# A change to a kernel

A Trainium2 kernel in Tile for eight cores. Each change is traced through the code before it is run; then its result is given, and at the end why.

## The inputs

From the reference program:

~~~python
kernel_name = 'mk_flamingo_gated_d1_seqx_r2_4d1db9'
~~~

The reference program's inputs, by name, type and shape, before any split over the cores:

~~~text
x: bfloat16 [8, 512, 512]
ctx_1024: bfloat16 [8, 512, 512]
g_xattn: bfloat16 [1]
g_ffn: bfloat16 [1]
L0_xattn_Wq: bfloat16 [512, 512]
L0_xattn_bq: bfloat16 [512]
L0_xattn_Wk: bfloat16 [512, 512]
L0_xattn_bk: bfloat16 [512]
L0_xattn_Wv: bfloat16 [512, 512]
L0_xattn_bv: bfloat16 [512]
L0_xattn_Wo: bfloat16 [512, 512]
L0_xattn_bo: bfloat16 [512]
L0_ffn_Wr: bfloat16 [512, 8]
L0_ffn_br: bfloat16 [8]
L0_ffn_W1: bfloat16 [8, 512, 2048]
L0_ffn_b1: bfloat16 [8, 2048]
L0_ffn_W2: bfloat16 [8, 2048, 512]
L0_ffn_b2: bfloat16 [8, 512]
~~~

## The kernel

This version passes the check below. Parts that the changes do not touch are left out, as marked.

~~~python
import math
import numpy as np
import concourse.bass as bass
from concourse import mybir
from concourse.masks import make_identity
from concourse.libnrt import ArmIdentity, PhysicalAddress, get_dma_mask_from_physical
F32 = mybir.dt.float32
BF = mybir.dt.bfloat16
U32 = mybir.dt.uint32
I32 = mybir.dt.int32
ACT = mybir.ActivationFunctionType
ALU = mybir.AluOpType
AX = mybir.AxisListType
GROUPS = [list(range(8))]
ARMS = 512
CAP = 615
SLOTS = 640
NKEY = 32
KBITS = (5, 10, 15, 20, 24)
ROUNDS = len(KBITS)
BIG = 1.0e6
SAFE = 60.0 * 60.0 * 32.0
def input_shard_spec():
    s = ("core_a", "core_b", "hbm")
    return {
        "x": (s, None, None),
        "ctx_1024": (s, None, None),
        "L0_ffn_W1": (s, None, None),
        "L0_ffn_b1": (s, None),
        "L0_ffn_W2": (s, None, None),
        "L0_ffn_b2": (s, None),
    }
# ... lines 33 to 35 left out
    at = 0
    def add(name, a):
        nonlocal at
        a = np.asarray(a, np.float32)
        if a.ndim == 1:
            a = np.broadcast_to(a[None, :], (128, a.shape[0]))
        parts.append(a)
        cols[name] = (at, at + a.shape[1])
        at += a.shape[1]
# ... lines 45 to 56 left out
def kernel(tc, ins, outs):
    nc = tc.nc
    V, S, G, T = nc.vector, nc.scalar, nc.gpsimd, nc.tensor
# ... lines 60 to 63 left out
    with contextlib.ExitStack() as es:
        sb = es.enter_context(tc.sbuf_pool(name="sb", bufs=1))
        wk = es.enter_context(tc.sbuf_pool(name="wk", bufs=3))
        dr = es.enter_context(tc.tile_pool(name="dr", bufs=1, space=bass.MemoryType.DRAM))
        pa_cm = tc.sbuf_pool(name="pa", bufs=1)
        pa = pa_cm.__enter__()
        pa_cm2 = tc.sbuf_pool(name="wkP", bufs=12)
        wkP = pa_cm2.__enter__()
        psS = es.enter_context(tc.psum_pool(name="psS", bufs=2))
        psO = es.enter_context(tc.psum_pool(name="psO", bufs=2))
        psG = es.enter_context(tc.psum_pool(name="psG", bufs=2))
        pid = nc.sync.partition_id()
        es.enter_context(tc.manual_schedule())
        x_sb = pa.tile([128, 4, 512], BF, name="x_sb")
        xv = ins["x"][0].rearrange("(t p) d -> p t d", p=128)
        wT = {nm: pa.tile([128, 4, 512], BF, name="T_" + nm) for nm in ("Wk", "ctx", "Wq", "Wv", "Wo")}
        src = {"Wk": ins["L0_xattn_Wk"][:, :], "ctx": ins["ctx_1024"][0], "Wq": ins["L0_xattn_Wq"][:, :],
               "Wv": ins["L0_xattn_Wv"][:, :], "Wo": ins["L0_xattn_Wo"][:, :]}
        def load_T(nm, lo=0, hi=512):
            nc.sync.dma_start_transpose(out=wT[nm][:, :, lo:hi], in_=src[nm][lo:hi, :])
        brow = sb.tile([24, 128], BF, name="brow")
        g2 = sb.tile([128, 2], BF, name="g2")
        bv_b = pa.tile([128, 512], BF, name="bv_b")
        bo_b = pa.tile([128, 512], BF, name="bo_b")
        br_b = sb.tile([128, 8], BF, name="br_b")
        wr = sb.tile([128, 4, 8], BF, name="wr")
        b2r = sb.tile([128, 512], BF, name="b2r")
        wsink2 = sb.tile([128, 8], F32, name="wsink2")
        ct = sb.tile([128, ctab.shape[1]], F32, name="ct")
        w1 = sb.tile([128, 4, 2048], BF, name="w1")
        w2 = sb.tile([128, 16, 512], BF, name="w2")
# ... lines 95 to 114 left out
        def C(name):
            a, b = ccol[name]
            return ct[:, a:b]
        ones_bf = sb.tile([128, 128], BF, name="ones_bf")
        V.memset(ones_bf[:], 1.0)
        warm = pa.tile([128, 512], BF, name="warm")
        V.memset(warm[:], 0.0)
        nhalf = sb.tile([128, 8], F32, name="nhalf")
        G.memset(nhalf[:], -0.5)
        ident = sb.tile([128, 128], BF, name="ident")
        make_identity(nc, ident[:])
        identf = pa.tile([128, 128], F32, name="identf")
        G.tensor_copy(identf[:], ident[:])
        ej = pa.tile([128, 4, 32], BF, name="ej")
# ... lines 129 to 131 left out
        tg = sb.tile([128, 2], F32, name="tg")
        S.activation(tg[:], nhalf[:, 0:2], ACT.Tanh)
        pw = psO.tile([128, 512], F32, name="po")
        def spin(n):
            for i in range(n):
                T.matmul(pw[:], lhsT=ones_bf[:], rhs=warm[:], start=True, stop=True)
        spin(12)
        bias = sb.tile([128, 24], F32, name="bias")
        pb = psG.tile([128, 4, 128], BF, name="pg")
        T.transpose(pb[:, 0, 0:24], brow[:], ident[0:24, 0:24])
        S.copy(bias[:], pb[:, 0, 0:24])
        def transpose4(src_, dst, cp):
            pt = psG.tile([128, 4, 128], BF, name="pg")
            for dc in range(4):
                T.transpose(pt[:, dc, :], src_[:, dc * 128:(dc + 1) * 128], ident[:])
            cp(dst, pt[:])
        def ln_stats(src_):
            st = wk.tile([128, 6], F32, name="st")
            mv = wk.tile([128, 4], F32, name="mv")
            V.bn_stats(st[:], src_)
            V.bn_aggr(mv[:, 0:2], st[:])
            V.tensor_scalar(out=mv[:, 2:3], in0=mv[:, 1:2], scalar1=1e-5, scalar2=None, op0=ALU.add)
            G.tensor_tensor(out=mv[:, 3:4], in0=mv[:, 2:3], in1=nhalf[:, 0:1], op=ALU.pow)
            return mv
        def ln_apply(src_, dst, mv):
            V.tensor_scalar(out=dst, in0=src_, scalar1=mv[:, 0:1], scalar2=mv[:, 3:4], op0=ALU.subtract, op1=ALU.mult)
        xn = pa.tile([128, 4, 512], BF, name="xn")
        xnT = pa.tile([128, 4, 512], BF, name="xnT")
        QT = pa.tile([128, 4, 512], BF, name="QT")
        KT = pa.tile([128, 4, 512], BF, name="KT")
        Vt = pa.tile([128, 4, 512], BF, name="Vt")
        sqK = pa.tile([128, 4, 512], BF, name="sqK")
        sqQ = pa.tile([128, 4, 512], BF, name="sqQ")
        xb = pa.tile([128, 4, 512], F32, name="xb")
        tbo = pa.tile([128, 512], F32, name="tbo")
        OT = pa.tile([128, 4, 512], BF, name="OT")
        x2 = sb.tile([128, 4, 512], F32, name="x2")
        xn2 = sb.tile([128, 4, 512], BF, name="xn2")
        logits = sb.tile([128, 4, 8], F32, name="logits")
        gsend = sb.tile([128, 8, 4], F32, name="gsend")
        oh1 = sb.tile([128, 4, 8], F32, name="oh1")
        oh2 = sb.tile([128, 4, 8], F32, name="oh2")
        ppool = pa
        scale = 1.0 / math.sqrt(32.0)
        def proj_T(dst, w, rhs, j, bcol, eng, lo=0, hi=512):
            pq = psG.tile([128, 512], F32, name="pg")
            for dc in range(4):
                T.matmul(pq[:, 0:hi - lo], lhsT=w[:, dc, j * 128:(j + 1) * 128], rhs=rhs[:, dc, lo:hi], start=(dc == 0), stop=(dc == 3))
            if eng == "act":
                S.activation(dst[:, j, lo:hi], pq[:, 0:hi - lo], ACT.Identity, bias=bias[:, bcol:bcol + 1], scale=1.0)
            else:
                V.tensor_scalar(out=dst[:, j, lo:hi], in0=pq[:, 0:hi - lo], scalar1=bias[:, bcol:bcol + 1], scalar2=None, op0=ALU.add)
        def K(j, eng="dve"):
            proj_T(KT, wT["Wk"], wT["ctx"], j, 4 + j, eng)
            G.tensor_tensor(out=sqK[:, j], in0=KT[:, j], in1=KT[:, j], op=ALU.mult)
        def Q(j, qc, eng="dve"):
            proj_T(QT, wT["Wq"], xnT, j, j, eng, qc * 256, qc * 256 + 256)
            if qc == 1:
                G.tensor_tensor(out=sqQ[:, j], in0=QT[:, j], in1=QT[:, j], op=ALU.mult)
        def proj_V(kt):
            pv_ = psG.tile([128, 512], F32, name="pg")
            for dc in range(4):
                T.matmul(pv_[:], lhsT=wT["ctx"][:, dc, kt * 128:(kt + 1) * 128], rhs=wT["Wv"][:, dc, :], start=(dc == 0), stop=(dc == 3))
            V.tensor_tensor(out=Vt[:, kt, :], in0=pv_[:], in1=bv_b[:], op=ALU.add)
        units = [(qc, j, kh, pr) for qc in range(2) for j in range(4) for kh in range(2) for pr in range(2)]
        def scores(u):
            qc, j, kh, pr = u
            ps = psS.tile([128, 2, 512], F32, name="ps")
            for kl in range(2):
                kt = kh * 2 + kl
                for i in range(2):
                    r = 32 * (2 * pr + i)
                    T.matmul(ps[:, i, kl * 256:(kl + 1) * 256], lhsT=KT[r:r + 32, j, kt * 128:(kt + 1) * 128],
                             rhs=QT[r:r + 32, j, qc * 256:(qc + 1) * 256], start=True, stop=True, tile_position=(r, 0))
            return ps
        def expo(ps):
            P = wkP.tile([128, 2, 512], BF, name="P")
            S.activation(P[:], ps[:], ACT.Exp, scale=scale)
            return P
        os_t = {}
        Ou = pa.tile([128, 4, 256], F32, name="Ou")
        Ssb = pa.tile([128, 256], F32, name="Ssb")
        Rq = pa.tile([128, 2, 4, 4], F32, name="Rq")
        Rw = pa.tile([128, 2, 4, 4, 32], F32, name="Rw")
        def pv(qc, j, kh, Ps):
            if kh == 0 and j == 0 and qc == 0:
                os_t[1] = psO.tile([128, 2, 256], F32, name="po")
            if kh == 0 and (j % 2 == 0 or qc == 1):
                os_t[0] = psO.tile([128, 2, 256], F32, name="po")
            os_ = os_t[0]
            sm_ = os_t[1][:, 0, :] if qc == 0 else os_[:, 1, :]
            o_ = os_[:, j % 2, :] if qc == 0 else os_[:, 0, :]
            for kl in range(2):
                kt = kh * 2 + kl
                first = kt == 0
                last = kt == 3
                for h in range(4):
                    T.matmul(o_[32 * h:32 * h + 32, :], lhsT=Vt[:, kt, (4 * j + h) * 32:(4 * j + h + 1) * 32],
                             rhs=Ps[h // 2][:, h % 2, kl * 256:(kl + 1) * 256],
                             start=(first and (j % 2 == 0 or qc == 1)), stop=last, tile_position=(0, 32 * h), skip_group_check=True)
                for h in range(4):
                    T.matmul(sm_[32 * h:32 * h + 32, :], lhsT=(ej[:, j, :] if qc == 0 else ones_bf[:, 0:32]),
                             rhs=Ps[h // 2][:, h % 2, kl * 256:(kl + 1) * 256],
                             start=(first and j == 0 and qc == 0), stop=(last and (j == 3 or qc == 1)), tile_position=(0, 32 * h), skip_group_check=True)
            if kh == 1 and qc == 0:
                V.tensor_copy(Ou[:, j, :], o_)
                if j == 3:
                    V.tensor_copy(Ssb[:], sm_)
            if kh == 1 and qc == 1:
                rc = wk.tile([128, 256], F32, name="rc")
                for c0, c1 in (((0, 256),) if j < 3 else ((0, 128), (128, 256))):
                    V.reciprocal(rc[:, c0:c1], sm_[:, c0:c1])
                    V.tensor_tensor(out=OT[:, j, 256 + c0:256 + c1], in0=o_[:, c0:c1], in1=rc[:, c0:c1], op=ALU.mult)
        def norm_T(qc, big):
            pt = psG.tile([128, 2, 128], F32, name="pg")
            for t in range(2):
                T.transpose(pt[:, t, :], Ssb[:, t * 128:(t + 1) * 128], identf[:])
            V.reciprocal(Rq[:].rearrange("p t j h -> p t h j"), pt[:].rearrange("p t (h c) -> p t h c", c=32)[:, :, :, 0:4])
            big(Rw[:, 0], Rq[:, 0].unsqueeze(3).to_broadcast([128, 4, 4, 32]))
            big(Rw[:, 1], Rq[:, 1].unsqueeze(3).to_broadcast([128, 4, 4, 32]))
        def norm_R(qc, j0):
            pr_ = psG.tile([128, 2, 256], F32, name="pg")
            for jj in range(2):
                for t in range(2):
                    T.matmul(pr_[:, jj, t * 128:(t + 1) * 128], lhsT=Rw[:, t, j0 + jj].rearrange("p h c -> p (h c)"), rhs=identf[:],
                             start=True, stop=True)
            V.tensor_tensor(out=OT[:, j0:j0 + 2, qc * 256:(qc + 1) * 256], in0=pr_[:], in1=Ou[:, j0:j0 + 2, :], op=ALU.mult)
        tails = {}
        def tail_A(tt):
            py = psG.tile([128, 512], F32, name="pg")
            for j in range(4):
                T.matmul(py[:], lhsT=OT[:, j, tt * 128:(tt + 1) * 128], rhs=wT["Wo"][:, j, :], start=(j == 0), stop=(j == 3))
            V.scalar_tensor_tensor(out=x2[:, tt], in0=py[:], scalar=tg[:, 0:1], in1=xb[:, tt], op0=ALU.mult, op1=ALU.add)
            tails[tt] = ln_stats(x2[:, tt])
        def tail_N(tt):
            ln_apply(x2[:, tt], xn2[:, tt], tails[tt])
        def tail_B(tt, cp):
            xT = wk.tile([128, 4, 128], BF, name="xT")
            transpose4(xn2[:, tt], xT[:], cp)
            tails[tt] = xT
        def tail_C(tt):
            xT = tails[tt]
            pl = psG.tile([128, 8], F32, name="pg")
            for dc in range(4):
                T.matmul(pl[:], lhsT=xT[:, dc, :], rhs=wr[:, dc, :], start=(dc == 0), stop=(dc == 3))
            V.tensor_tensor(out=logits[:, tt, :], in0=pl[:], in1=br_b[:], op=ALU.add)
        def gate(t0, t1):
            n = t1 - t0
            srt = wk.tile([128, 4, 8], F32, name="srt")
            ids = wk.tile([128, 4, 8], U32, name="ids")
            idf = wk.tile([128, 4, 8], F32, name="idf")
            ex = wk.tile([128, 4, 8], F32, name="ex")
            sm = wk.tile([128, 4], F32, name="sm")
            for tt in range(t0, t1):
                V.max(out=srt[:, tt, :], in_=logits[:, tt, :])
            V.tensor_tensor(out=ex[:, t0:t1], in0=logits[:, t0:t1], in1=srt[:, t0:t1, 0:1].to_broadcast([128, n, 8]), op=ALU.subtract)
            S.activation(ex[:, t0:t1], ex[:, t0:t1], ACT.Exp)
            for tt in range(t0, t1):
                V.max_index(out=ids[:, tt, :], in_max=srt[:, tt, :], in_values=logits[:, tt, :])
            V.tensor_copy(idf[:, t0:t1], ids[:, t0:t1])
            i8 = C("iota8").unsqueeze(1).to_broadcast([128, n, 8])
            V.tensor_tensor(out=oh1[:, t0:t1], in0=i8, in1=idf[:, t0:t1, 0:1].to_broadcast([128, n, 8]), op=ALU.is_equal)
            V.tensor_tensor(out=oh2[:, t0:t1], in0=i8, in1=idf[:, t0:t1, 1:2].to_broadcast([128, n, 8]), op=ALU.is_equal)
            V.reduce_sum(out=sm[:, t0:t1], in_=ex[:, t0:t1], axis=AX.X)
            V.reciprocal(sm[:, t0:t1], sm[:, t0:t1])
            msk = wk.tile([128, 4, 8], F32, name="msk")
            V.tensor_tensor(out=msk[:, t0:t1], in0=oh1[:, t0:t1], in1=oh2[:, t0:t1], op=ALU.add)
            V.tensor_tensor(out=ex[:, t0:t1], in0=ex[:, t0:t1], in1=sm[:, t0:t1].unsqueeze(2).to_broadcast([128, n, 8]), op=ALU.mult)
            V.tensor_tensor(out=gsend[:].rearrange("p e t -> p t e")[:, t0:t1], in0=ex[:, t0:t1], in1=msk[:, t0:t1], op=ALU.mult)
        qk = sb.tile([128, 4], F32, name="qk")
        flag = sb.tile([1, 1], I32, name="flag")
        blk = pa.tile([128, 32], BF, name="blk")
        okh = pa.tile([128, 1], BF, name="okh")
        def bound(sq, col):
            pg_ = psG.tile([128, 512], F32, name="pg")
            for j in range(4):
                T.matmul(pg_[32 * j:32 * j + 32, :], lhsT=blk[:], rhs=sq[:, j, :], start=True, stop=True, tile_position=(0, 32 * j), skip_group_check=True)
            V.reduce_max(out=qk[:, col:col + 1], in_=pg_[:], axis=AX.X)
        def bound_ok():
            V.tensor_tensor(out=qk[:, 2:3], in0=qk[:, 0:1], in1=qk[:, 1:2], op=ALU.mult)
            V.tensor_scalar(out=okh[:], in0=qk[:, 2:3], scalar1=SAFE, scalar2=None, op0=ALU.is_le)
        def bound_flag():
            pf = psG.tile([128, 8], F32, name="pg")
            T.matmul(pf[0:1, 0:1], lhsT=okh[:], rhs=ones_bf[:, 0:1], start=True, stop=True)
            V.tensor_copy(flag[:], pf[0:1, 0:1])
        def ln1(tt):
            mv = ln_stats(x_sb[:, tt])
            return mv
        def ln1_apply(tt, mv, cp):
            ln_apply(x_sb[:, tt], xn[:, tt], mv)
            transpose4(xn[:, tt], xnT[:, :, tt * 128:(tt + 1) * 128], cp)
        mvs = {}
        for tt in range(2):
            mvs[tt] = ln1(tt)
        for tt in range(2):
            ln_apply(x_sb[:, tt], xn[:, tt], mvs[tt])
        K(0, "act")
        K(1, "dve")
        transpose4(xn[:, 0], xnT[:, :, 0:128], V.tensor_copy)
        transpose4(xn[:, 1], xnT[:, :, 128:256], V.tensor_copy)
        Q(0, 0, "dve")
        wsink = pa.tile([128, 8], F32, name="wsink")
        def base():
            S.activation(tg[:], g2[:], ACT.Tanh)
            G.tensor_copy(blk[:], C("blk"))
            G.tensor_scalar(out=tbo[:], in0=bo_b[:], scalar1=tg[:, 0:1], scalar2=None, op0=ALU.mult)
            for tt in range(4):
                G.tensor_tensor(out=xb[:, tt], in0=tbo[:], in1=x_sb[:, tt], op=ALU.add)
        def xT(tt):
            transpose4(xn[:, tt], xnT[:, :, tt * 128:(tt + 1) * 128], V.tensor_copy)
        bg = {
            0: [lambda: K(2), lambda: V.tensor_copy(wsink[:], pw[:, 0:8])],
            1: [lambda: proj_V(0)],
            2: [lambda: Q(1, 0)],
            3: [lambda: proj_V(1)],
            4: [lambda: proj_V(2), lambda: mvs.update({2: ln1(2)})],
            5: [lambda: proj_V(3), lambda: mvs.update({3: ln1(3)})],
            6: [lambda: Q(2, 0), lambda: [ln_apply(x_sb[:, t], xn[:, t], mvs[t]) for t in (2, 3)], lambda: base()],
            7: [lambda: K(3)],
            8: [lambda: xT(2)],
            9: [lambda: Q(3, 0)],
            10: [lambda: xT(3)],
            11: [lambda: Q(0, 1)],
            12: [lambda: Q(1, 1)],
            13: [lambda: Q(2, 1)],
            14: [lambda: Q(3, 1)],
            15: [lambda: bound(sqK, 0)],
            17: [lambda: norm_T(0, G.tensor_copy)],
            18: [lambda: bound(sqQ, 1)],
            19: [lambda: norm_R(0, 0), bound_ok],
            20: [lambda: norm_R(0, 2)],
            22: [lambda: tail_A(0)],
            23: [lambda: tail_N(0), bound_flag],
            24: [lambda: tail_A(1)],
            25: [lambda: tail_N(1)],
            26: [lambda: tail_B(0, V.tensor_copy)],
            28: [lambda: tail_C(0), lambda: tail_B(1, V.tensor_copy)],
            30: [lambda: tail_C(1)],
            31: [lambda: gate(0, 2)],
        }
        pvs = {4: [0], 6: [1], 8: [2], 9: [3], 10: [4], 12: [5]}
        for m in range(6, 16):
# ... lines 374 to 376 left out
        for n in range(32):
            nxt = scores(units[n + 1]) if n + 1 < 32 else None
            Ps[n] = expo(cur)
            cur = nxt
            for m in pvs.get(n, []):
                qc, j, kh, pr = units[2 * m]
                pv(qc, j, kh, (Ps[2 * m], Ps[2 * m + 1]))
# ... lines 384 to 386 left out
        def exact_attention():
            with tc.For_i(0, 4, 1) as qt, tc.For_i(0, 4, 1) as j:
                qs = wk.tile([128, 1, 128], BF, name="qs_")
                ks = wk.tile([128, 1, 512], BF, name="ks_")
                vs = wk.tile([128, 4, 128], BF, name="vs_")
                ot = wk.tile([128, 1, 128], BF, name="ot_")
                V.tensor_copy(qs[:], QT[:, bass.ds(j, 1), bass.ds(qt * 128, 128)])
                V.tensor_copy(ks[:], KT[:, bass.ds(j, 1), :])
                V.tensor_copy(vs[:], Vt[:, :, bass.ds(j * 128, 128)])
                for i in range(4):
                    r = 32 * i
                    ps = psS.tile([128, 2, 512], F32, name="ps")
                    T.matmul(ps[:, 0, :], lhsT=qs[r:r + 32, 0, :], rhs=ks[r:r + 32, 0, :], start=True, stop=True, tile_position=(r, 0))
                    mx = wk.tile([128, 4], F32, name="mx")
                    V.reduce_max(out=mx[:, 0:1], in_=ps[:, 0, :], axis=AX.X)
                    V.tensor_scalar(out=mx[:, 1:2], in0=mx[:, 0:1], scalar1=-scale, scalar2=None, op0=ALU.mult)
                    Pf = wk.tile([128, 512], F32, name="Pf")
                    S.activation(Pf[:], ps[:, 0, :], ACT.Exp, bias=mx[:, 1:2], scale=scale, accum_out=mx[:, 2:3])
                    V.reciprocal(mx[:, 3:4], mx[:, 2:3])
                    Pn = wk.tile([128, 512], BF, name="Pn")
                    V.tensor_scalar(out=Pn[:], in0=Pf[:], scalar1=mx[:, 3:4], scalar2=None, op0=ALU.mult)
                    PT = wk.tile([128, 4, 128], BF, name="PT")
                    transpose4(Pn[:], PT[:], V.tensor_copy)
                    po = psO.tile([128, 2, 256], F32, name="po")
                    for kt in range(4):
                        T.matmul(po[r:r + 32, 0, 0:128], lhsT=vs[:, kt, r:r + 32], rhs=PT[:, kt, :],
                                 start=(kt == 0), stop=(kt == 3), tile_position=(0, r), skip_group_check=True)
                    V.tensor_copy(ot[r:r + 32, 0, :], po[r:r + 32, 0, 0:128])
                V.tensor_copy(OT[:, bass.ds(j, 1), bass.ds(qt * 128, 128)], ot[:])
            for tt in range(2):
                tail_A(tt)
                tail_N(tt)
                tail_B(tt, V.tensor_copy)
                tail_C(tt)
            gate(0, 2)
        safe = nc.values_load(flag[0:1, 0:1], min_val=0, max_val=128)
        with tc.If(safe < 128):
            exact_attention()
        tail_A(2)
        tail_N(2)
        tail_A(3)
        tail_B(2, S.copy)
        tail_N(3)
        tail_C(2)
        tail_B(3, S.copy)
        tail_C(3)
        gate(2, 4)
        pa_cm2.__exit__(None, None, None)
        pa_cm.__exit__(None, None, None)
        pb_ = es.enter_context(tc.sbuf_pool(name="pb", bufs=1, reuse_waits="tile"))
        xall = dr.tile([4, 8, 128, 512], BF, name="xall")
        R = sb.tile([128, 8, 4], F32, name="R")
        with tc.collective(replica_groups=GROUPS, shared_outs=[xall[:], R[:]], sems=5) as cc:
            cc.remote_dma_broadcast_einops(R[:], gsend[:], remote_sem=cc.sems[4], rearrange="R p S f -> S p R f")
            for tt in range(4):
                cc.remote_dma_broadcast_einops(xall[tt], xn2[:, tt, :], remote_sem=cc.sems[tt], repeat="R p f -> S R p f")
            cc.wait_inc(cc.sems[4], 16, acquire=[R[:]])
            for tt in range(4):
                cc.wait_inc(cc.sems[tt], 16, acquire=[xall[tt]])
        Rf = R[:].rearrange("p b t -> p (b t)")
        tab = sb.tile([128, 66], F32, name="tab")
        G.tensor_copy(tab[:, 64:65], C("pcol"))
        G.tensor_copy(tab[:, 32:64], Rf)
        zero32 = sb.tile([128, 32], F32, name="zero32")
        G.memset(zero32[:], 0.0)
        pw2 = psO.tile([128, 512], F32, name="po")
        def spin2(n):
            for i in range(n):
                T.matmul(pw2[:], lhsT=ones_bf[:], rhs=w1[:, 0, 0:512], start=True, stop=True)
        lo = sb.tile([128, 1], F32, name="lo")
        V.memset(lo[:], 1e-30)
        W = [2.0 ** -b for b in KBITS]
        thr = wk.tile([128, NKEY], F32, name="thr")
        V.tensor_scalar(out=thr[:], in0=C("kp1"), scalar1=W[0], scalar2=None, op0=ALU.mult)
        spin2(4)
        for r in range(ROUNDS):
            nk = NKEY if r < ROUNDS - 1 else NKEY // 2
            cmp = wk.tile([128, 32, NKEY], BF, name="cmp")
            V.tensor_tensor(out=cmp[:, :, 0:nk], in0=Rf.unsqueeze(2).to_broadcast([128, 32, nk]),
                            in1=thr[:, 0:nk].unsqueeze(1).to_broadcast([128, 32, nk]), op=ALU.is_ge)
            pc = psG.tile([128, 4, NKEY], F32, name="pg")
# ... lines 468 to 473 left out
            if r + 1 < ROUNDS:
                bthr = wk.tile([128, NKEY], F32, name="bthr")
                V.tensor_scalar(out=bthr[:], in0=C("kp1"), scalar1=W[r + 1], scalar2=lo[:], op0=ALU.mult, op1=ALU.add)
            cnt = wk.tile([128, NKEY], F32, name="cnt")
            V.reduce_sum(out=cnt[:, 0:nk], in_=pc[:, :, 0:nk].rearrange("p a k -> p k a"), axis=AX.X)
            sel = wk.tile([128, NKEY], F32, name="sel")
            nsel = wk.tile([128, 1], F32, name="nsel")
            V.tensor_scalar(out=sel[:, 0:nk], in0=cnt[:, 0:nk], scalar1=float(CAP) - 0.5, scalar2=None, op0=ALU.is_ge, op1=ALU.add, accum_out=nsel[:])
            if r + 1 < ROUNDS:
                thr = wk.tile([128, NKEY], F32, name="thr")
                V.scalar_tensor_tensor(out=thr[:], in0=nsel[:].to_broadcast([128, NKEY]), scalar=W[r], in1=bthr[:], op0=ALU.mult, op1=ALU.add)
        V.scalar_tensor_tensor(out=lo[:], in0=nsel[:], scalar=W[-1], in1=lo[:], op0=ALU.mult, op1=ALU.add)
        mask = sb.tile([128, 32], F32, name="mask")
        V.tensor_scalar(out=mask[:], in0=Rf, scalar1=lo[:], scalar2=None, op0=ALU.is_ge)
        cs = sb.tile([128, 32], F32, name="cs")
        V.tensor_tensor_scan(out=cs[:], data0=mask[:], data1=zero32[:], initial=0.0, op0=ALU.add, op1=ALU.add)
        pbase = psG.tile([128, 8], F32, name="pg")
        T.matmul(pbase[:, 0:1], lhsT=C("tri"), rhs=cs[:, 31:32], start=True, stop=True)
        spin2(3)
        be = sb.tile([128, 2], F32, name="be")
        V.tensor_copy(be[:, 0:1], pbase[:, 0:1])
        V.tensor_tensor(out=be[:, 1:2], in0=pbase[:, 0:1], in1=cs[:, 31:32], op=ALU.add)
        V.scalar_tensor_tensor(out=tab[:, 0:32], in0=cs[:], scalar=be[:, 0:1], in1=mask[:], op0=ALU.add, op1=ALU.mult)
        oh_a = sb.tile([128, SLOTS], F32, name="oh_a")
        OH = sb.tile([128, SLOTS], F32, name="OH")
        er = sb.tile([128, 5, 32], F32, name="er")
        gt = sb.tile([128, 5, 32], F32, name="gt")
        tgs = sb.tile([128, 5, 32], F32, name="tgs")
        rowf = sb.tile([128, 5], F32, name="rowf")
        gs = sb.tile([128, 5], F32, name="gs")
        rowi = sb.tile([128, 5], I32, name="rowi")
        xg = pb_.tile([128, 5, 512], BF, name="xg")
        xrows = xall[:].rearrange("t b p d -> (t b p) d")
        SL = ((0, 2), (2, 5))
        pts = []
        def onehot(c0, c1):
            V.tensor_scalar(out=oh_a[:, c0 * 128:c1 * 128], in0=C("iota")[:, c0 * 128:c1 * 128], scalar1=be[:, 0:1], scalar2=None, op0=ALU.is_ge)
            V.scalar_tensor_tensor(out=OH[:, c0 * 128:c1 * 128], in0=C("iota")[:, c0 * 128:c1 * 128], scalar=be[:, 1:2],
                                   in1=oh_a[:, c0 * 128:c1 * 128], op0=ALU.is_lt, op1=ALU.mult)
            pt = psG.tile([128, 3, 66], F32, name="pg")
            for c in range(c0, c1):
                T.matmul(pt[:, c - c0, 0:65], lhsT=OH[:, c * 128:(c + 1) * 128], rhs=tab[:, 0:65], start=True, stop=True)
            pts.append(pt)
        def rows(k):
            (c0, c1), pt = SL[k], pts[k]
            for c in range(c0, c1):
                V.scalar_tensor_tensor(out=er[:, c], in0=pt[:, c - c0, 0:32], scalar=C("slot1")[:, c:c + 1], in1=C("frow"),
                                       op0=ALU.is_equal, op1=ALU.mult, accum_out=rowf[:, c:c + 1])
            V.tensor_tensor(out=rowi[:, c0:c1], in0=rowf[:, c0:c1], in1=pt[:, 0:c1 - c0, 64], op=ALU.add)
            for c in range(c0, c1):
                G.indirect_dma_start(out=xg[:, c, :], out_offset=None, in_=xrows,
                                     in_offset=bass.IndirectOffsetOnAxis(ap=rowi[:, c:c + 1].bitcast(U32), axis=0))
        def gates(k):
            (c0, c1), pt = SL[k], pts[k]
            V.tensor_copy(tgs[:, c0:c1], pt[:, 0:c1 - c0, 32:64])
            for c in range(c0, c1):
                V.scalar_tensor_tensor(out=gt[:, c], in0=pt[:, c - c0, 0:32], scalar=C("slot1")[:, c:c + 1], in1=tgs[:, c],
                                       op0=ALU.is_equal, op1=ALU.mult, accum_out=gs[:, c:c + 1])
        onehot(0, 2)
        spin2(6)
        rows(0)
        onehot(2, 5)
        spin2(8)
        rows(1)
        gates(0)
        gates(1)
        V.tensor_scalar(out=gs[:], in0=gs[:], scalar1=tg[:, 1:2], scalar2=None, op0=ALU.mult)
        slot = sb.tile([128, 32], F32, name="slot")
        V.tensor_scalar(out=slot[:], in0=cs[:], scalar1=be[:, 0:1], scalar2=-1.0, op0=ALU.add, op1=ALU.add)
        ok = sb.tile([128, 32], F32, name="ok")
        V.scalar_tensor_tensor(out=ok[:], in0=slot[:], scalar=float(CAP) - 0.5, in1=mask[:], op0=ALU.is_lt, op1=ALU.mult)
        ssend = sb.tile([128, 8, 4], F32, name="ssend")
        ssf = ssend[:].rearrange("p b t -> p (b t)")
        V.scalar_tensor_tensor(out=ssf, in0=slot[:], scalar=-BIG, in1=ok[:], op0=ALU.add, op1=ALU.mult)
        V.tensor_scalar(out=ssf, in0=ssf, scalar1=BIG, scalar2=None, op0=ALU.add)
        b2g = pb_.tile([128, 5, 512], F32, name="b2g")
        Q = sb.tile([128, 8, 4], F32, name="Q")
        with tc.collective(replica_groups=GROUPS, shared_outs=[Q[:]], sems=1) as cc:
            cc.remote_dma_broadcast_einops(Q[:], ssend[:], remote_sem=cc.sems[0], rearrange="R p S f -> S p R f")
            cc.wait_inc(cc.sems[0], 16, acquire=[Q[:]])
        for c in range(5):
            G.tensor_scalar(out=b2g[:, c], in0=b2r[:], scalar1=gs[:, c:c + 1], scalar2=None, op0=ALU.mult)
        S.copy(wsink2[:], pw2[:, 0:8])
        xgT = pb_.tile([128, 4, SLOTS], BF, name="xgT")
        hT = pb_.tile([128, 16, SLOTS], BF, name="hT")
        def mm1(lo_, hi_):
            n_ = hi_ - lo_
            for hh in range(16):
                ph = psS.tile([128, 2, 512], F32, name="ps")
                for dc in range(4):
                    T.matmul(ph[:, 0, 0:n_], lhsT=w1[:, dc, hh * 128:(hh + 1) * 128], rhs=xgT[:, dc, lo_:hi_],
                             start=(dc == 0), stop=(dc == 3))
                S.activation(hT[:, hh, lo_:hi_], ph[:, 0, 0:n_], ACT.Silu, bias=bias[:, 8 + hh:9 + hh], scale=1.0)
        for c in range(2):
            transpose4(xg[:, c, :], xgT[:, :, c * 128:(c + 1) * 128], V.tensor_copy)
        mm1(0, 256)
        for c in range(2, 5):
            transpose4(xg[:, c, :], xgT[:, :, c * 128:(c + 1) * 128], V.tensor_copy)
        mm1(256, CAP)
        ybuf = [dr.tile([8, SLOTS, 256], BF, name="ybuf%d" % h) for h in range(2)]
        qo = sb.tile([128, 8, 4], F32, name="qo")
        V.tensor_tensor(out=qo[:], in0=Q[:], in1=C("eoff").unsqueeze(2).to_broadcast([128, 8, 4]), op=ALU.add)
        yi = sb.tile([128, 2, 4], I32, name="yi")
        for k, oh in enumerate((oh1, oh2)):
            qm = wk.tile([128, 4, 8], F32, name="qm")
            V.tensor_tensor(out=qm[:], in0=qo[:].rearrange("p e t -> p t e"), in1=oh[:], op=ALU.mult)
            qs = wk.tile([128, 4], F32, name="qs")
            V.reduce_sum(out=qs[:], in_=qm[:], axis=AX.X)
            V.tensor_copy(yi[:, k, :], qs[:])
        yg = [pb_.tile([128, 2, 4, 256], BF, name="yg%d" % h) for h in range(2)]
        fall = [pb_.tile([128, 4, 8, 256], BF, name="fall%d" % h) for h in range(2)]
        fin = [pb_.tile([128, 4, 256], BF, name="fin%d" % h) for h in range(2)]
# ... lines 586 to 588 left out
        ylast = [pb_.tile([128, 256], BF, name="ylast%d" % h) for h in range(2)]
        for h in range(2):
            G.memset(ylast[h][:], 0.0)
        def mm2(h, c):
            m = min(128, CAP - c * 128)
            py = psO.tile([128, 512], F32, name="po")
            for hh in range(16):
                T.matmul(py[0:m, 0:256], lhsT=hT[:, hh, c * 128:c * 128 + m], rhs=w2[:, hh, h * 256:(h + 1) * 256], start=(hh == 0), stop=(hh == 15))
            yo = ylast[h] if m < 128 else wk.tile([128, 256], BF, name="yo")
            V.scalar_tensor_tensor(out=yo[0:m, :], in0=py[0:m, 0:256], scalar=gs[0:m, c:c + 1], in1=b2g[0:m, c, h * 256:(h + 1) * 256],
                                   op0=ALU.mult, op1=ALU.add)
            return yo
        def chip(arm):
            lo = int(arm) - int(arm) % 8
            by_rank = {}
            for k in range(lo, lo + 8):
                by_rank[ArmIdentity(k, n=ARMS).logical % 8] = k % 128
            return by_rank
        def bcast(cc, sem, h, c, yo):
            cc.remote_dma_broadcast_einops(ybuf[h][:, c * 128:(c + 1) * 128, :], yo[:], remote_sem=sem, repeat="R p f -> S R p f")
        with tc.collective(replica_groups=GROUPS, shared_outs=[ybuf[0][:]], sems=1) as cc:
            for c in range(5):
                bcast(cc, cc.sems[0], 0, c, mm2(0, c))
            cc.wait_inc(cc.sems[0], 80, acquire=[ybuf[0][:]])
        with tc.collective(replica_groups=GROUPS, shared_outs=[ybuf[1][:], fall[0][:], fall[1][:]], sems=6) as cc:
            def gather(h, tt):
                yrows = ybuf[h][:].rearrange("e s d -> (e s) d")
                for k in range(2):
                    G.indirect_dma_start(out=yg[h][:, k, tt, :], out_offset=None, in_=yrows,
                                         in_offset=bass.IndirectOffsetOnAxis(ap=yi[:, k, tt:tt + 1].bitcast(U32), axis=0),
                                         oob_is_err=False)
            def combine(h, tt):
                t1 = wk.tile([128, 256], F32, name="t1")
                V.tensor_tensor(out=t1[:], in0=x2[:, tt, h * 256:(h + 1) * 256], in1=yg[h][:, 0, tt, :], op=ALU.add)
                V.tensor_tensor(out=fin[h][:, tt], in0=t1[:], in1=yg[h][:, 1, tt, :], op=ALU.add)
            def send(h, tts, sem):
                for arm in tc.SwitchCoreId([mybir.EngineType.Pool], n=ARMS):
                    rank, ids = arm.logical % 8, chip(arm)
                    if rank:
                        to = PhysicalAddress.from_phys(ids[0], node_id=arm.node_id_4)
                        for tt in tts:
                            cc.remote_dma(fall[h][:, tt, rank, :], fin[h][:, tt, :], remote_sem=cc.sems[sem], pid=to.pnc, routing_id=to.rid,
                                          dma_engine_mask=get_dma_mask_from_physical(int(arm) % 128, ids[0]))
                    else:
                        n = len(tts) * sum(get_dma_mask_from_physical(ids[r], ids[0]).bit_count() for r in range(1, 8))
                        cc.wait_inc(cc.sems[sem], n, acquire=[fall[h][:, tts[0]:tts[-1] + 1]])
            for c in range(4):
                bcast(cc, cc.sems[0], 1, c, mm2(1, c))
                gather(0, c)
            for tt in range(2):
                combine(0, tt)
            send(0, [0, 1], 1)
            bcast(cc, cc.sems[0], 1, 4, mm2(1, 4))
            cc.wait_inc(cc.sems[0], 80, acquire=[ybuf[1][:]])
            for tt in range(2, 4):
                combine(0, tt)
            send(0, [2, 3], 2)
            gather(1, 0)
            gather(1, 1)
            combine(1, 0)
            combine(1, 1)
            gather(1, 2)
            send(1, [0, 1], 3)
            gather(1, 3)
            combine(1, 2)
            combine(1, 3)
            send(1, [2], 4)
            send(1, [3], 5)
        ov = out.rearrange("b (t p) (h d) -> p t b h d", p=128, h=2)
        with tc.If(pid == 0):
            for h in range(2):
                for tt in range(4):
                    nc.sync.dma_start(out=ov[:, tt, 0, h, :], in_=fin[h][:, tt])
                    nc.sync.dma_start(out=ov[:, tt, 1:8, h, :], in_=fall[h][:, tt, 1:8])
~~~

## The check

Each version is built for the chip and then run in the instruction-level simulator with its race detector on. The run must end, and the outputs must be finite and agree with the reference within bounds. A version can fail by a data race, a semaphore race, a deadlock, NaN or inf, wrong values, a read of memory that it has not written, or a refusal by the build. The simulator fills memory that was never written with NaN and refuses most reads of bytes that still belong to an earlier tile. Tile gives a tile its slot at its first write; tiles of one tag take their slots in the order in which the code first writes them, while other ready work may be reordered; a deadlock over slots is found when the kernel is built. The race detector takes semaphore waits and drains, with what follows from them, as order. Queue order serves between TensorE's matmuls and transposes, except in the row-tile case below; on another engine it does not order a compute instruction's write after an earlier compute instruction's read, whatever the distance. It also counts as data races, when nothing orders them, two engines on one PSUM bank and 32-partition quadrant, reads included; two matmuls from different row tiles of one tiling mode into one bank and quadrant; and two Pool instructions in which different Q7 cores both read or both write the same 16 partitions, the cores being counted from each operand's start partition. A wait on an engine's compute instruction covers its earlier compute instructions. Most reads of SBUF or PSUM bytes last written under another tensor's name are refused, padding included.

## Change 1, to the kernel above

~~~diff
--- before.py
+++ after.py
@@ -162,8 +162,10 @@
         Vt = pa.tile([128, 4, 512], BF, name="Vt")
         sqK = pa.tile([128, 4, 512], BF, name="sqK")
         sqQ = pa.tile([128, 4, 512], BF, name="sqQ")
-        xb = pa.tile([128, 4, 512], F32, name="xb")
         tbo = pa.tile([128, 512], F32, name="tbo")
+        tboh = pa.tile([128, 512], BF, name="tboh")
+        tb2 = pa.tile([64, 512], BF, name="tb2")
+        G.memset(tb2[:], 0.0)
         OT = pa.tile([128, 4, 512], BF, name="OT")
         x2 = sb.tile([128, 4, 512], F32, name="x2")
         xn2 = sb.tile([128, 4, 512], BF, name="xn2")
@@ -214,13 +216,13 @@
         Rq = pa.tile([128, 2, 4, 4], F32, name="Rq")
         Rw = pa.tile([128, 2, 4, 4, 32], F32, name="Rw")
         def pv(qc, j, kh, Ps):
-            if kh == 0 and j == 0 and qc == 0:
+            direct = qc == 1 and j == 3
+            if kh == 0 and j == 0:
                 os_t[1] = psO.tile([128, 2, 256], F32, name="po")
-            if kh == 0 and (j % 2 == 0 or qc == 1):
+            if kh == 0 and j % 2 == 0:
                 os_t[0] = psO.tile([128, 2, 256], F32, name="po")
-            os_ = os_t[0]
-            sm_ = os_t[1][:, 0, :] if qc == 0 else os_[:, 1, :]
-            o_ = os_[:, j % 2, :] if qc == 0 else os_[:, 0, :]
+            sm_ = os_t[1][:, 1 if direct else 0, :]
+            o_ = os_t[0][:, j % 2, :]
             for kl in range(2):
                 kt = kh * 2 + kl
                 first = kt == 0
@@ -228,43 +230,57 @@
                 for h in range(4):
                     T.matmul(o_[32 * h:32 * h + 32, :], lhsT=Vt[:, kt, (4 * j + h) * 32:(4 * j + h + 1) * 32],
                              rhs=Ps[h // 2][:, h % 2, kl * 256:(kl + 1) * 256],
-                             start=(first and (j % 2 == 0 or qc == 1)), stop=last, tile_position=(0, 32 * h), skip_group_check=True)
+                             start=(first and j % 2 == 0), stop=last, tile_position=(0, 32 * h), skip_group_check=True)
                 for h in range(4):
-                    T.matmul(sm_[32 * h:32 * h + 32, :], lhsT=(ej[:, j, :] if qc == 0 else ones_bf[:, 0:32]),
+                    T.matmul(sm_[32 * h:32 * h + 32, :], lhsT=(ones_bf[:, 0:32] if direct else ej[:, j, :]),
                              rhs=Ps[h // 2][:, h % 2, kl * 256:(kl + 1) * 256],
-                             start=(first and j == 0 and qc == 0), stop=(last and (j == 3 or qc == 1)), tile_position=(0, 32 * h), skip_group_check=True)
-            if kh == 1 and qc == 0:
+                             start=(first and j == 0), stop=(last and (j == 3 or (qc == 1 and j == 2))), tile_position=(0, 32 * h), skip_group_check=True)
+            if kh == 1 and not direct:
                 V.tensor_copy(Ou[:, j, :], o_)
-                if j == 3:
+                if j == (2 if qc else 3):
                     V.tensor_copy(Ssb[:], sm_)
-            if kh == 1 and qc == 1:
+            if kh == 1 and direct:
                 rc = wk.tile([128, 256], F32, name="rc")
-                for c0, c1 in (((0, 256),) if j < 3 else ((0, 128), (128, 256))):
+                for c0, c1 in ((0, 128), (128, 256)):
                     V.reciprocal(rc[:, c0:c1], sm_[:, c0:c1])
-                    V.tensor_tensor(out=OT[:, j, 256 + c0:256 + c1], in0=o_[:, c0:c1], in1=rc[:, c0:c1], op=ALU.mult)
+                    V.scalar_tensor_tensor(out=OT[:, j, 256 + c0:256 + c1], in0=o_[:, c0:c1], scalar=tg[:, 0:1], in1=rc[:, c0:c1], op0=ALU.mult, op1=ALU.mult)
         def norm_T(qc, big):
             pt = psG.tile([128, 2, 128], F32, name="pg")
             for t in range(2):
                 T.transpose(pt[:, t, :], Ssb[:, t * 128:(t + 1) * 128], identf[:])
-            V.reciprocal(Rq[:].rearrange("p t j h -> p t h j"), pt[:].rearrange("p t (h c) -> p t h c", c=32)[:, :, :, 0:4])
-            big(Rw[:, 0], Rq[:, 0].unsqueeze(3).to_broadcast([128, 4, 4, 32]))
-            big(Rw[:, 1], Rq[:, 1].unsqueeze(3).to_broadcast([128, 4, 4, 32]))
-        def norm_R(qc, j0):
+            n = 3 if qc else 4
+            V.reciprocal(Rq[:, :, 0:n].rearrange("p t j h -> p t h j"), pt[:].rearrange("p t (h c) -> p t h c", c=32)[:, :, :, 0:n])
+            V.tensor_scalar(out=Rq[:, :, 0:n], in0=Rq[:, :, 0:n], scalar1=tg[:, 0:1], scalar2=None, op0=ALU.mult)
+            for t in range(2):
+                big(Rw[:, t, 0:n], Rq[:, t, 0:n].unsqueeze(3).to_broadcast([128, n, 4, 32]))
+        def norm_R(qc, j0, nj=2):
             pr_ = psG.tile([128, 2, 256], F32, name="pg")
-            for jj in range(2):
+            for jj in range(nj):
                 for t in range(2):
                     T.matmul(pr_[:, jj, t * 128:(t + 1) * 128], lhsT=Rw[:, t, j0 + jj].rearrange("p h c -> p (h c)"), rhs=identf[:],
                              start=True, stop=True)
-            V.tensor_tensor(out=OT[:, j0:j0 + 2, qc * 256:(qc + 1) * 256], in0=pr_[:], in1=Ou[:, j0:j0 + 2, :], op=ALU.mult)
+            V.tensor_tensor(out=OT[:, j0:j0 + nj, qc * 256:(qc + 1) * 256], in0=pr_[:, 0:nj], in1=Ou[:, j0:j0 + nj, :], op=ALU.mult)
         tails = {}
+        def tail_P(tt):
+            py = psG.tile([128, 512], F32, name="pg")
+            T.matmul(py[:], lhsT=ident[:], rhs=x_sb[:, tt], start=True, stop=False)
+            T.matmul(py[:], lhsT=ones_bf[0:64, :], rhs=tb2[:], start=False, stop=False)
+            tails[tt] = py
         def tail_A(tt):
-            py = psG.tile([128, 512], F32, name="pg")
+            py = tails[tt]
             for j in range(4):
-                T.matmul(py[:], lhsT=OT[:, j, tt * 128:(tt + 1) * 128], rhs=wT["Wo"][:, j, :], start=(j == 0), stop=(j == 3))
-            V.scalar_tensor_tensor(out=x2[:, tt], in0=py[:], scalar=tg[:, 0:1], in1=xb[:, tt], op0=ALU.mult, op1=ALU.add)
-            tails[tt] = ln_stats(x2[:, tt])
-        def tail_N(tt):
-            ln_apply(x2[:, tt], xn2[:, tt], tails[tt])
+                T.matmul(py[:], lhsT=OT[:, j, tt * 128:(tt + 1) * 128], rhs=wT["Wo"][:, j, :], start=False, stop=(j == 3))
+            mv = ln_stats(py[:])
+            S.copy(x2[:, tt], py[:])
+            tails[tt] = mv
+        def tail_N(tt, eng="dve"):
+            mv = tails[tt]
+            if eng == "act":
+                nm = wk.tile([128, 1], F32, name="nm")
+                V.scalar_tensor_tensor(out=nm[:], in0=mv[:, 0:1], scalar=-1.0, in1=mv[:, 3:4], op0=ALU.mult, op1=ALU.mult)
+                S.activation(xn2[:, tt], x2[:, tt], ACT.Identity, bias=nm[:], scale=mv[:, 3:4])
+            else:
+                ln_apply(x2[:, tt], xn2[:, tt], mv)
         def tail_B(tt, cp):
             xT = wk.tile([128, 4, 128], BF, name="xT")
             transpose4(xn2[:, tt], xT[:], cp)
@@ -335,8 +351,9 @@
             S.activation(tg[:], g2[:], ACT.Tanh)
             G.tensor_copy(blk[:], C("blk"))
             G.tensor_scalar(out=tbo[:], in0=bo_b[:], scalar1=tg[:, 0:1], scalar2=None, op0=ALU.mult)
-            for tt in range(4):
-                G.tensor_tensor(out=xb[:, tt], in0=tbo[:], in1=x_sb[:, tt], op=ALU.add)
+            G.tensor_copy(tboh[:], tbo[:])
+            G.tensor_copy(tb2[0:1, :], tbo[0:1, :])
+            G.tensor_tensor(out=tb2[32:33, :], in0=tbo[32:33, :], in1=tboh[32:33, :], op=ALU.subtract)
         def xT(tt):
             transpose4(xn[:, tt], xnT[:, :, tt * 128:(tt + 1) * 128], V.tensor_copy)
         bg = {
@@ -360,14 +377,17 @@
             18: [lambda: bound(sqQ, 1)],
             19: [lambda: norm_R(0, 0), bound_ok],
             20: [lambda: norm_R(0, 2)],
+            21: [lambda: tail_P(0)],
             22: [lambda: tail_A(0)],
-            23: [lambda: tail_N(0), bound_flag],
+            23: [lambda: tail_N(0), bound_flag, lambda: tail_P(1)],
             24: [lambda: tail_A(1)],
             25: [lambda: tail_N(1)],
             26: [lambda: tail_B(0, V.tensor_copy)],
-            28: [lambda: tail_C(0), lambda: tail_B(1, V.tensor_copy)],
-            30: [lambda: tail_C(1)],
-            31: [lambda: gate(0, 2)],
+            27: [lambda: tail_C(0), lambda: tail_B(1, V.tensor_copy)],
+            28: [lambda: tail_C(1)],
+            29: [lambda: norm_T(1, G.tensor_copy), lambda: gate(0, 2)],
+            30: [lambda: norm_R(1, 0)],
+            31: [lambda: norm_R(1, 2, 1)],
         }
         pvs = {4: [0], 6: [1], 8: [2], 9: [3], 10: [4], 12: [5]}
         for m in range(6, 16):
@@ -411,26 +431,39 @@
                     for kt in range(4):
                         T.matmul(po[r:r + 32, 0, 0:128], lhsT=vs[:, kt, r:r + 32], rhs=PT[:, kt, :],
                                  start=(kt == 0), stop=(kt == 3), tile_position=(0, r), skip_group_check=True)
-                    V.tensor_copy(ot[r:r + 32, 0, :], po[r:r + 32, 0, 0:128])
+                    V.tensor_scalar(out=ot[r:r + 32, 0, :], in0=po[r:r + 32, 0, 0:128], scalar1=tg[r:r + 32, 0:1], scalar2=None, op0=ALU.mult)
                 V.tensor_copy(OT[:, bass.ds(j, 1), bass.ds(qt * 128, 128)], ot[:])
-            for tt in range(2):
+            for tt in range(4):
+                tail_P(tt)
                 tail_A(tt)
                 tail_N(tt)
                 tail_B(tt, V.tensor_copy)
                 tail_C(tt)
             gate(0, 2)
+            gate(2, 4)
         safe = nc.values_load(flag[0:1, 0:1], min_val=0, max_val=128)
+        pwt = psS.tile([128, 2, 512], F32, name="ps")
+        def spin3(n):
+            for i in range(n):
+                T.matmul(pwt[:, 0, :], lhsT=ones_bf[:], rhs=warm[:], start=True, stop=True)
+        tail_P(2)
+        tail_P(3)
+        spin3(3)
+        tail_A(2)
+        tail_A(3)
+        tail_N(2)
+        tail_N(3, "act")
+        spin3(5)
+        tail_B(2, V.tensor_copy)
+        tail_C(2)
+        tail_B(3, V.tensor_copy)
+        tail_C(3)
+        spin3(5)
+        S.copy(wsink[:], pwt[:, 0, 0:8])
+        gate(2, 4)
         with tc.If(safe < 128):
             exact_attention()
-        tail_A(2)
-        tail_N(2)
-        tail_A(3)
-        tail_B(2, S.copy)
-        tail_N(3)
-        tail_C(2)
-        tail_B(3, S.copy)
-        tail_C(3)
-        gate(2, 4)
+        S.activation(wsink2[:], nhalf[:], ACT.Silu)
         pa_cm2.__exit__(None, None, None)
         pa_cm.__exit__(None, None, None)
         pb_ = es.enter_context(tc.sbuf_pool(name="pb", bufs=1, reuse_waits="tile"))
@@ -498,7 +531,7 @@
         OH = sb.tile([128, SLOTS], F32, name="OH")
         er = sb.tile([128, 5, 32], F32, name="er")
         gt = sb.tile([128, 5, 32], F32, name="gt")
-        tgs = sb.tile([128, 5, 32], F32, name="tgs")
+        tgs = sb.tile([128, 5, 64], F32, name="tgs")
         rowf = sb.tile([128, 5], F32, name="rowf")
         gs = sb.tile([128, 5], F32, name="gs")
         rowi = sb.tile([128, 5], I32, name="rowi")
@@ -520,14 +553,14 @@
                 V.scalar_tensor_tensor(out=er[:, c], in0=pt[:, c - c0, 0:32], scalar=C("slot1")[:, c:c + 1], in1=C("frow"),
                                        op0=ALU.is_equal, op1=ALU.mult, accum_out=rowf[:, c:c + 1])
             V.tensor_tensor(out=rowi[:, c0:c1], in0=rowf[:, c0:c1], in1=pt[:, 0:c1 - c0, 64], op=ALU.add)
+            V.tensor_copy(tgs[:, c0:c1], pt[:, 0:c1 - c0, 0:64])
             for c in range(c0, c1):
                 G.indirect_dma_start(out=xg[:, c, :], out_offset=None, in_=xrows,
                                      in_offset=bass.IndirectOffsetOnAxis(ap=rowi[:, c:c + 1].bitcast(U32), axis=0))
         def gates(k):
             (c0, c1), pt = SL[k], pts[k]
-            V.tensor_copy(tgs[:, c0:c1], pt[:, 0:c1 - c0, 32:64])
             for c in range(c0, c1):
-                V.scalar_tensor_tensor(out=gt[:, c], in0=pt[:, c - c0, 0:32], scalar=C("slot1")[:, c:c + 1], in1=tgs[:, c],
+                V.scalar_tensor_tensor(out=gt[:, c], in0=tgs[:, c, 0:32], scalar=C("slot1")[:, c:c + 1], in1=tgs[:, c, 32:64],
                                        op0=ALU.is_equal, op1=ALU.mult, accum_out=gs[:, c:c + 1])
         onehot(0, 2)
         spin2(6)
@@ -535,6 +568,10 @@
         onehot(2, 5)
         spin2(8)
         rows(1)
+        xgT = pb_.tile([128, 4, SLOTS], BF, name="xgT")
+        transpose4(xg[:, 0, :], xgT[:, :, 0:128], V.tensor_copy)
+        S.copy(wsink2[:], pw2[:, 0:8])
+        transpose4(xg[:, 1, :], xgT[:, :, 128:256], S.copy)
         gates(0)
         gates(1)
         V.tensor_scalar(out=gs[:], in0=gs[:], scalar1=tg[:, 1:2], scalar2=None, op0=ALU.mult)
@@ -553,23 +590,23 @@
             cc.wait_inc(cc.sems[0], 16, acquire=[Q[:]])
         for c in range(5):
             G.tensor_scalar(out=b2g[:, c], in0=b2r[:], scalar1=gs[:, c:c + 1], scalar2=None, op0=ALU.mult)
-        S.copy(wsink2[:], pw2[:, 0:8])
-        xgT = pb_.tile([128, 4, SLOTS], BF, name="xgT")
         hT = pb_.tile([128, 16, SLOTS], BF, name="hT")
-        def mm1(lo_, hi_):
+        def xg_T(c, cp):
+            transpose4(xg[:, c, :], xgT[:, :, c * 128:(c + 1) * 128], cp)
+        def mm1(lo_, hi_, between):
             n_ = hi_ - lo_
-            for hh in range(16):
+            for i in range(8):
                 ph = psS.tile([128, 2, 512], F32, name="ps")
-                for dc in range(4):
-                    T.matmul(ph[:, 0, 0:n_], lhsT=w1[:, dc, hh * 128:(hh + 1) * 128], rhs=xgT[:, dc, lo_:hi_],
-                             start=(dc == 0), stop=(dc == 3))
-                S.activation(hT[:, hh, lo_:hi_], ph[:, 0, 0:n_], ACT.Silu, bias=bias[:, 8 + hh:9 + hh], scale=1.0)
-        for c in range(2):
-            transpose4(xg[:, c, :], xgT[:, :, c * 128:(c + 1) * 128], V.tensor_copy)
-        mm1(0, 256)
-        for c in range(2, 5):
-            transpose4(xg[:, c, :], xgT[:, :, c * 128:(c + 1) * 128], V.tensor_copy)
-        mm1(256, CAP)
+                for a in range(2):
+                    hh = 2 * i + a
+                    for dc in range(4):
+                        T.matmul(ph[:, a, 0:n_], lhsT=w1[:, dc, hh * 128:(hh + 1) * 128], rhs=xgT[:, dc, lo_:hi_],
+                                 start=(dc == 0), stop=(dc == 3))
+                    S.activation(hT[:, hh, lo_:hi_], ph[:, a, 0:n_], ACT.Silu, bias=bias[:, 8 + hh:9 + hh], scale=1.0)
+                for f in between.get(i, ()):
+                    f()
+        mm1(0, 256, {4: [lambda: xg_T(2, V.tensor_copy)], 5: [lambda: xg_T(3, V.tensor_copy)], 6: [lambda: xg_T(4, V.tensor_copy)]})
+        mm1(256, CAP, {})
         ybuf = [dr.tile([8, SLOTS, 256], BF, name="ybuf%d" % h) for h in range(2)]
         qo = sb.tile([128, 8, 4], F32, name="qo")
         V.tensor_tensor(out=qo[:], in0=Q[:], in1=C("eoff").unsqueeze(2).to_broadcast([128, 8, 4]), op=ALU.add)
@@ -610,7 +647,7 @@
             for c in range(5):
                 bcast(cc, cc.sems[0], 0, c, mm2(0, c))
             cc.wait_inc(cc.sems[0], 80, acquire=[ybuf[0][:]])
-        with tc.collective(replica_groups=GROUPS, shared_outs=[ybuf[1][:], fall[0][:], fall[1][:]], sems=6) as cc:
+        with tc.collective(replica_groups=GROUPS, shared_outs=[ybuf[1][:], fall[0][:], fall[1][:]], sems=7) as cc:
             def gather(h, tt):
                 yrows = ybuf[h][:].rearrange("e s d -> (e s) d")
                 for k in range(2):
@@ -635,25 +672,18 @@
             for c in range(4):
                 bcast(cc, cc.sems[0], 1, c, mm2(1, c))
                 gather(0, c)
-            for tt in range(2):
+            combine(0, 0)
+            bcast(cc, cc.sems[0], 1, 4, mm2(1, 4))
+            cc.wait_inc(cc.sems[0], 80, acquire=[ybuf[1][:]])
+            for tt in range(1, 4):
                 combine(0, tt)
             send(0, [0, 1], 1)
-            bcast(cc, cc.sems[0], 1, 4, mm2(1, 4))
-            cc.wait_inc(cc.sems[0], 80, acquire=[ybuf[1][:]])
-            for tt in range(2, 4):
-                combine(0, tt)
             send(0, [2, 3], 2)
-            gather(1, 0)
-            gather(1, 1)
-            combine(1, 0)
-            combine(1, 1)
-            gather(1, 2)
-            send(1, [0, 1], 3)
-            gather(1, 3)
-            combine(1, 2)
-            combine(1, 3)
-            send(1, [2], 4)
-            send(1, [3], 5)
+            for tt in range(4):
+                gather(1, tt)
+            for tt in range(4):
+                combine(1, tt)
+                send(1, [tt], 3 + tt)
         ov = out.rearrange("b (t p) (h d) -> p t b h d", p=128, h=2)
         with tc.If(pid == 0):
             for h in range(2):
~~~

### Trace

1. Diff inventory.
 - `xb` goes (8 KiB per partition of pool `pa`). `tboh` [128,512] and `tb2` [64,512], both BF (1 KiB each), come, with a Pool memset of `tb2`.
 - `pv`: qc=1 now uses the summed layout for j=0..2 and a `direct` path for j=3. It touches both `po` slots, `Ou`, `Ssb`, `OT`.
 - `norm_T`/`norm_R`: n=3 for qc=1; `tg` is folded into `Rq`.
 - `tail_P` is new and opens the `pg` accumulation. `tail_A` continues it, and `S.copy` fills `x2`. `tail_N` gains an ACT form with tag `nm`.
 - `base` writes `tboh`, `tb2[0:1]`, `tb2[32:33]`.
 - The `bg` timetable changes at 21, 23, 27..31.
 - `exact_attention` covers four tails and moves after the normal tails. `spin3` uses a `ps` slot.
 - `tgs` grows to 64 columns and is copied inside `rows`.
 - `xgT` transposes move up; `mm1` uses both banks of `ph`.
 - The last collective has 7 semaphores and a new order.

2. `tb2` values. Row 0 holds bf16(tbo), and row 32 holds `tbo[32:33] - tboh[32:33]`, the rounding residue. `bo_b` is a [128,512] bias tile that the old code added per token row, so its rows are copies. Ones over K=64 give high + low, the rest being zero from the memset. Every byte that `rhs=tb2[:]` reads is written under that name first.

3. Pool cores. The subtract starts at partition 32, so by the checker's counting core 0 handles 32..47, while the full-height `G.memset(tb2)`, `G.tensor_scalar(tbo)` and `G.tensor_copy(tboh[:], tbo[:])` reach them with core 2. Can they race? The Trainium skill's GPSIMD page says consecutive Pool instructions are no barrier between cores and a completion wait is needed. The subtract reads `tboh`, so it has a tracked read-after-write on the copy, the latest full-height one; a wait on it covers the earlier memset and multiply. That orders the conflicting reads of `tbo` and writes of `tb2`.

4. Pool instructions after the subtract. K(3)'s `sqK` multiply also spans partitions 32..47, with core 2, and its data dependency is on VectorE for `KT`, not on the subtract. It shares no bytes with it: `sqK`/`KT` against `tb2`/`tbo`/`tboh`. If the rule means bytes, this closes. If it means the partitions alone, a race remains unless the builder adds an order. This stays as a residual risk.

5. `pv` slots, `po` bufs=2. At qc=1, j=0, m=8, `os_t[0]` and `os_t[1]` need both slots. The qc=0 sums are freed by the `Ssb` copy and the j=2,3 outputs by the `Ou` copies, both issued at m=7. At j=2 a new output tile needs the j=0,1 slot, freed by the `Ou[:, 1]` copy. No cycle appears.

6. Written-bits. At qc=1, j=0, kt=0 each head's start clears its quadrant of the sums bank. Sums for j=0,1,2 accumulate in columns 0..255. `direct` writes columns 256..511 without start: bits clear, so kt=0 overwrites and kt=1..3 add. For outputs, j=3 is the odd half of the bank cleared at j=2, so its first write also overwrites. The `Ssb` copy and the later `direct` matmuls share a bank; the tile tracker serializes the two engines within one tensor.

7. `norm_T(1)`. Rows 32h+0..2 hold sums and row 32h+3 is zero; n=3 means the zero is never inverted. Shapes: `Rq[:, :, 0:3]` as p t h j is [128,2,4,3], as is `pt`'s slice. `Rw[:, t, 0:3]` matches [128,3,4,32]. `norm_R(1,0)` uses j=0,1 and `norm_R(1,2,1)` uses j=2; none reads `Rw` j=3.

8. Timing of `Ssb`. `norm_T(1)` at n=29 needs m=13, whose P tiles exist after n=27. The rest of the `pvs` table (374 to 376) is left out, as is the loop end; the printed m=4 at 10 and m=5 at 12 do not decide m=13. Nothing printed puts m=13 after 29. Overwriting `Ou[:, 0]` at m=9 is safe in data terms: its P tiles exist at n=19, and the earlier read in `norm_R(0,0)` is tracked.

9. Scaling. `tg` enters `Rq` (j by `norm_R`), the direct multiply (j=3) and the exact path's `ot`. Each path has it once. `py` is then x + gated bias + Wo·(tg·O), the old x2. The identity matmul carries bf16 `x_sb` exactly.

10. `pg` bufs=2. `tail_P(0)` at 21 is used at 22. At 23, `pf` then `py(1)` are two slots at most. After the loop `tail_P(2)` and `tail_P(3)` take both; `tail_A(2)` and `tail_A(3)` allocate nothing and free both before `tail_B`. No deadlock.

11. `tail_A` reads `py` from VectorE (`bn_stats`) and ScalarE (`S.copy`). The Trainium skill's PSUM page makes even two reads of one bank and quadrant collide. Both touch the same tile, which the tracker serializes. The copy waiting in ACT's queue does not block what it needs: TensorE's `tail_A` is issued before the later scores.

12. Row tiles: the K=64 matmul and the K=128 ones in `py` sit at row 0 and are not different row tiles of one mode. Their order is TensorE's issue order.

13. `spin3` writes `pwt`, one `ps` slot, copied to `wsink` before the If. `warm` and `wsink` live in `pa`, which closes after it. The exact path overwrites tracked `OT`, `x2`, `xn2` and gate data before the sends.

14. `rows`/`gates`: `tgs` copies columns 0:64, all within the 65 written. `pts` are then finished, so the early transposes find `pg` slots. `nm` bias and `mv` scale are [128,1] and legal on ScalarE.

15. `mm1`: `ph[:, 0]` and `ph[:, 1]` are separate 2 KiB banks; n_ is 256, then 359. Chunks 2..4 of `xgT` are written at i=4..6, before `mm1(256, CAP)`.

16. Final collective: indices 3+tt reach 6, and sems=7 holds 0..6. Every core issues its fifth broadcast before the 80 wait, so no core waits on one that has not sent. Rank 0's counts use len(tts)=2,2,1,1,1,1, matching the senders.

17. Space: `pa` shrinks by 6 KiB; `sb` grows by 640 bytes and `wk` by a few. Small.

18. No certain failure was found. The riskiest access is the subtract at partition 32, closed for its own bytes by its dependence on the `tboh` copy; what remains is a strict partition reading of that rule (a race) and the hidden `pvs` lines. The forecast is a pass.

Verdict before the run: it passes the check (chance of passing: 64 in 100).

### Result

The version passed the check.

## Why change 1 passed

A near version deadlocked:

~~~text
concourse.bass_interp.DeadlockException: Deadlock detected!
Tile pg_1630 (needed by I-1631, InstMatmult from kernel.py::146) is waiting for a slot of tag 'pg' (without tag= or offset=, a tile's tag is its name) of pool 'psG' (bufs=2); all of that tag's slots are held by pg_1584, pg_1604.
If the tiles on a line above must be live at the same time, raise bufs= for their tag or give some of them another tag.
Core 0, ins I-1632, InstMatmult from kernel.py::146 deadlocked waiting for instruction I-1631, InstMatmult from kernel.py::146 to start in instruction I-1632
[cut]
~~~

From that version to this one:

~~~diff
--- before.py
+++ after.py
@@ -532,5 +532,5 @@
         er = sb.tile([128, 5, 32], F32, name="er")
         gt = sb.tile([128, 5, 32], F32, name="gt")
-        tgs = sb.tile([128, 5, 32], F32, name="tgs")
+        tgs = sb.tile([128, 5, 64], F32, name="tgs")
         rowf = sb.tile([128, 5], F32, name="rowf")
         gs = sb.tile([128, 5], F32, name="gs")
@@ -554,4 +554,5 @@
                                        op0=ALU.is_equal, op1=ALU.mult, accum_out=rowf[:, c:c + 1])
             V.tensor_tensor(out=rowi[:, c0:c1], in0=rowf[:, c0:c1], in1=pt[:, 0:c1 - c0, 64], op=ALU.add)
+            V.tensor_copy(tgs[:, c0:c1], pt[:, 0:c1 - c0, 0:64])
             for c in range(c0, c1):
                 G.indirect_dma_start(out=xg[:, c, :], out_offset=None, in_=xrows,
@@ -559,7 +560,6 @@
         def gates(k):
             (c0, c1), pt = SL[k], pts[k]
-            V.tensor_copy(tgs[:, c0:c1], pt[:, 0:c1 - c0, 32:64])
             for c in range(c0, c1):
-                V.scalar_tensor_tensor(out=gt[:, c], in0=pt[:, c - c0, 0:32], scalar=C("slot1")[:, c:c + 1], in1=tgs[:, c],
+                V.scalar_tensor_tensor(out=gt[:, c], in0=tgs[:, c, 0:32], scalar=C("slot1")[:, c:c + 1], in1=tgs[:, c, 32:64],
                                        op0=ALU.is_equal, op1=ALU.mult, accum_out=gs[:, c:c + 1])
         onehot(0, 2)
~~~

The most breakable place is tag `pg` of `psG`, which has `bufs=2`. `onehot(0, 2)` and `onehot(2, 5)` each put a `pt` in that tag, so both slots are taken when `transpose4(xg[:, 0, :], ...)` needs a third. The rule is that a slot returns only after its tile's last access, which for these two `pts` is a read. That reader must therefore not stand behind work that needs the slot.

Here `V.tensor_copy(tgs[:, c0:c1], pt[:, 0:c1 - c0, 0:64])` in `rows` is the last read of each `pt`, and it comes before the transposes. `gates` then reads only `tgs`, widened to 64 columns to hold both the slot numbers and the gate values.

The near version read `pt` inside `gates`, written after the transposes. Its message says pg_1630 waits while pg_1584 and pg_1604 hold all of the tag's slots. Line 146, counted from the first hunk's header, is the `T.transpose` in `transpose4`; in code order the waiting tile is the first early transpose's and the holders are the two `pts`. The transpose needed a release from VectorE reads in `gates`; in the code those come after the VectorE copy that waits for that transpose. The differing lines are these reads, the copy now in `rows` and the width of `tgs`. The simulator pass shows nothing about the chip; a chip run is not run.

The trace in hindsight. The forecast was right. Step 14 decided it: "pts are then finished, so the early transposes find `pg` slots". Step 18 nevertheless named the subtract as the riskiest access.

Step 3 is false in "full-height `G.memset(tb2)`": `tb2` has 64 partitions. Step 5 is false in "both issued at m=7": the j=2 `Ou` copy is issued at m=5, only j=3's at m=7. Step 16 is right that the fifth broadcast comes first, but false in "no core waits on one that has not sent": `cc.wait_inc` holds nothing there, and the later gathers of `ybuf[1]` wait for the 80, possibly for a core that has yet to send. Every core's fifth broadcast stands before those gathers, so this is no deadlock.

Step 7's zero row rests on the left-out `ej` lines. Step 8's m=13, and its "earlier read" before m=9, rest on the left-out `pvs` and loop lines. The pass settles these and step 4's doubt for the checker.

To carry over. When work that takes a slot of a full PSUM tag is moved ahead of code that still reads that tag's live tiles, and `tc.manual_schedule()` fixes the engines' order, check that a slot can come free for it: that the last read of enough of these tiles comes before the moved work, or is replaced by an earlier copy to SBUF.
